# A change to a kernel

A Trainium2 kernel in raw Bass. Each change is traced through the code before it is run; then its result is given, and at the end why.

## The inputs

From the reference program:

~~~python
kernel_name = 'mk_audio_tower_d1_tok_audfeat4096_r4_b67b80'
~~~

The reference program's inputs, by name, type and shape:

~~~text
x: float32 [32, 256, 256]
L0_tok_W_proj: float32 [1024, 1024]
L0_tok_b_proj: float32 [1024]
L0_tok_ln_g: float32 [1024]
L0_tok_ln_b: float32 [1024]
L0_tok_W_wgen: float32 [1024, 40]
L0_tok_b_wgen: float32 [40]
L0_tok_W_ff: float32 [1024, 1024]
L0_tok_b_ff: float32 [1024]
L0_attn_w_qkv: float32 [1536, 1024]
L0_attn_b_qkv: float32 [1536]
L0_attn_w_o: float32 [1024, 512]
L0_attn_b_o: float32 [1024]
L0_ffn_up: float32 [16, 64, 256]
L0_ffn_down: float32 [16, 256, 64]
L0_ffn_perm: int32 [1024]
~~~

## The kernel

This version passes the check below. Parts that the changes do not touch are left out, as marked.

~~~python
import concourse.bass as bass
from concourse import mybir
from contextlib import ExitStack
BATCH, FRAMES, CHANNELS, STRIDE = 32, 256, 256, 4
SEQ = FRAMES // STRIDE
D = CHANNELS * STRIDE
TOKENS = BATCH * SEQ
P = 128
KB = D // P
N = 512
CH = TOKENS // N
TILES = N // P
# ... lines 13 to 27 left out
def audio_tower(nc, x_t, w_proj, w_ff, w_gen, w_qkv_t, w_o_t, up, down, vecs, perm, *outs):
# ... lines 29 to 37 left out
    with ctx:
# ... lines 39 to 104 left out
        fo = [place(f"fo{i}", [P, N], F32, at)
# ... lines 106 to 149 left out
        w_ld = [sem(f"w_ld{i}") for i in range(RAW)]
        ff_used = sem("ff_used")
        w_hi = sem("w_hi")
        w_lo_v = sem("w_lo_v")
        w_lo_g = sem("w_lo_g")
# ... lines 155 to 160 left out
        ln_sum, ln_vac, ln_mean, ln_d, ln_sq, ln_var, ln_std, ln_rstd = (
            sem(s) for s in ("ln_sum", "ln_vac", "ln_mean", "ln_d", "ln_sq", "ln_var", "ln_std", "ln_rstd"))
        st_copied, mean_st, rstd_st, mean3_ok = sem("st_copied"), sem("mean_st"), sem("rstd_st"), sem("mean3_ok")
# ... lines 164 to 180 left out
        vs_ld, vs_hi, vs_lo, vs_used, o_mm, o_ev = (
            sem(s) for s in ("vs_ld", "vs_hi", "vs_lo", "vs_used", "o_mm", "o_ev"))
# ... lines 183 to 190 left out
        def since(e, s, c, per, k):
            if isinstance(c, int):
                if c * per + k > 0:
                    e.wait_ge(s, c * per + k)
            else:
                e.wait_ge(s, c * per + k)
# ... lines 197 to 204 left out
        def weight_units():
            units = []
            for half in range(2):
                for k in range(KB):
                    cols = slice(half * N, half * N + N)
                    units.append((w_proj[k * P:(k + 1) * P, cols], wp_h[:, k, cols], wp_l[:, k, cols], "v"))
            for half in range(2):
                for k in range(KB):
                    cols = slice(half * N, half * N + N)
                    units.append((w_ff[k * P:(k + 1) * P, cols], wf_h[:, k, cols], wf_l[:, k, cols],
                                  "v" if half == 0 and k < 4 else "g"))
            for k in range(KB):
                units.append((w_qkv_t[k * P:(k + 1) * P, 2 * PART:3 * PART], wv_h[:, k, :], wv_l[:, k, :], "v",
                              wv_r[:, k, :], k // 2 + 1))
            for k in range(KB):
                for col, h, l, who, r, dead in ((0, wq_h, wq_l, "g" if k < 4 else "v", wq_r, k // 2 + 1),
                                                (1, wk_h, wk_l, "v", wk_r, k + 1)):
                    units.append((w_qkv_t[k * P:(k + 1) * P, col * PART:(col + 1) * PART],
                                  h[:, k, :], l[:, k, :], who, r[:, k, :], dead))
            for half in range(2):
                for k in range(PAIRS):
                    cols = slice(half * N, half * N + N)
                    units.append((w_o_t[k * P:(k + 1) * P, cols], wo_h[:, k, cols], wo_l[:, k, cols], "g",
                                  wo_r[:, k, cols], None))
            return units
        units = weight_units()
        U_PROJ, U_FF, U_V, U_QK, U_O, U_END = 0, 16, 32, 40, 56, 64
        lo_before = [[sum(1 for u in units[:n] if u[3] == who) for n in range(len(units) + 1)] for who in "vg"]
        def one_seq(x, s):
            return x.rearrange("p (t s q) -> p s t q", s=2, q=SEQ)[:, s]
        def cv_out(n, h, s):
            return bank[cv_banks(n, h)[s]][:, 0:N // 2].rearrange("p (t q) -> p t q", q=SEQ)
        def wait_units(e, upto):
            if lo_before[0][upto]:
                e.wait_ge(w_lo_v, lo_before[0][upto])
            if lo_before[1][upto]:
                e.wait_ge(w_lo_g, lo_before[1][upto])
        def raw_load(e, u):
            src, _, _, _, raw, dead = units[u]
            if dead is None:
                e.wait_ge(v_mm, 4 * CH)
            elif dead == KB:
                e.wait_ge(ff_mm, 8 * CH)
            else:
                e.wait_ge(ff_used, dead)
            if u - RAW >= U_V:
                who = 0 if units[u - RAW][3] == "v" else 1
                e.wait_ge((w_lo_v, w_lo_g)[who], lo_before[who][u - RAW + 1])
            e.dma_start(raw, src).then_inc(w_ld[(u - U_V) % RAW], 16)
        def unit_landed(e, u):
            if u >= U_V:
                i = (u - U_V) % RAW
# ... lines 257 to 264 stand in the diff
            e.dma_start(stage[:, u % 4, :], src).then_inc(w_ld[u % 4], 16)
        def slot_count(u):
# ... lines 267 to 272 stand in the diff
            st, h, _ = unit_views(u)
            act.activation(h, st, ACT.Copy).then_inc(w_hi, 1)
        def unit_lo(e, u):
            e.wait_ge(w_hi, u + 1)
            unit_landed(e, u)
            st, h, l = unit_views(u)
            e.tensor_tensor(l, st, h.bitcast(F32), ALU.subtract)\
             .then_inc(w_lo_v if units[u][3] == "v" else w_lo_g, 1)
        def split3(pe, o, w_hl, x_hl, start, stop):
            (wh, wl), (xh, xl) = w_hl, x_hl
            pe.matmul(o, wh, xh, start=start, stop=False)
            pe.matmul(o, wh, xl, start=False, stop=False)
            return pe.matmul(o, wl, xh, start=False, stop=stop)
        def ln_sum_pool(g, L, blk):
            g.tensor_tensor(acc[:, :], blk(0), blk(1), ALU.add).then_inc(ln_sum, 1)
            for k in range(2, KB):
                since(g, ln_sum, L, 7, k - 1)
                g.tensor_tensor(acc[:, :], acc[:, :], blk(k), ALU.add).then_inc(ln_sum, 1)
        def ln_mean_pe(pe, L):
            since(pe, ln_sum, L, 7, 7)
            since(pe, ln_std, L - 1, 1, 1)
            pe.matmul(bank[LN_BANK][:, :], mean_w[:, :], acc[:, :], start=True, stop=True).then_inc(ln_mean, 1)
        def ln_center_dve(v, L, k, src, dst):
            if k == 0:
                since(v, ln_mean, L, 1, 1)
            v.tensor_tensor(dst, src, bank[LN_BANK][:, :], ALU.subtract).then_inc(ln_d, 1)
        def ln_square_act(act, L, k, d):
            since(act, ln_d, L, 8, k + 1)
            if k >= 2:
                since(act, ln_vac, L, 7, max(1, k - 2))
            act.activation(squares(L)[:, k % 2, :], d, ACT.Square).then_inc(ln_sq, 1)
        def squares(L):
            return sq0 if isinstance(L, int) and L in (CH - 1, CH) else sq
        def ln_var_add(g, L, k):
            since(g, ln_sq, L, 8, k + 1)
            if k > 1:
                since(g, ln_vac, L, 7, k - 1)
            t, at = (sq8, k) if L >= 3 * CH - 2 else (squares(L), k % 2)
            g.tensor_tensor(vacc[:, :], t[:, 0, :] if k == 1 else vacc[:, :], t[:, at, :],
                            ALU.add).then_inc(ln_vac, 1)
        def ln_var_pool(g, L):
            for k in range(1, KB):
                ln_var_add(g, L, k)
        def ln_var_pe(pe, L):
            since(pe, ln_vac, L, 7, 7)
            since(pe, ln_d, L, 8, 8)
            pe.matmul(bank[LN_BANK][:, :], mean_w[:, :], vacc[:, :], start=True, stop=True).then_inc(ln_var, 1)
        def ln_std_act(act, L, last_scale):
            since(act, ln_var, L, 1, 1)
            last_scale(act)
            act.activation(rstd[:, :], bank[LN_BANK][:, :], ACT.Sqrt, bias=eps[:, 0:1]).then_inc(ln_std, 1)
        def ln_rstd_dve(v, L):
            since(v, ln_std, L, 1, 1)
            v.reciprocal(rstd[:, :], rstd[:, :]).then_inc(ln_rstd, 1)
            since(v, ln_rstd, L, 1, 1)
        def stat_sum_pool(g, L, k, blk):
            if k > 1:
                since(g, ln_sum, L, 7, k - 1)
            g.tensor_tensor(acc[:, :], blk(0) if k == 1 else acc[:, :], blk(k), ALU.add).then_inc(ln_sum, 1)
        def stat_copy_act(act, L, S):
            since(act, mean_st, S - 1, 16, 16)
            since(act, ln_d, L - 1, 8, 8)
            since(act, ln_mean, L, 1, 1)
            act.activation(mean_t[:, :], bank[LN_BANK][:, :], ACT.Copy).then_inc(st_copied, 1)
# ... lines 337 to 342 stand in the diff
                since(e, ln_vac, L, 7, max(1, k - 2))
            dst = sq8[:, k, :] if L >= 3 * CH - 2 else sq[:, k % 2, :]
            e.tensor_tensor(dst, src, mean_t[:, :], ALU.subtract).then_inc(ln_d, 1)
        def stat_square_act(act, L, k):
            since(act, ln_d, L, 8, k + 1)
            d = sq8[:, k, :] if L >= 3 * CH - 2 else sq[:, k % 2, :]
            act.activation(d, d, ACT.Square).then_inc(ln_sq, 1)
        def stat_mean_pe(pe, L, b=LN_BANK):
            since(pe, ln_sum, L, 7, 7)
            pe.matmul(bank[b][:, :], mean_w[:, :], acc[:, :], start=True, stop=True).then_inc(ln_mean, 1)
        def stat_var_pe(pe, L, S, b=LN_BANK):
            since(pe, ln_vac, L, 7, 7)
            since(pe, st_copied, S, 1, 1)
            for t in range(TILES):
                mm = pe.matmul(bank[b][:, t:t + 1], vacc[:, t * P:(t + 1) * P], mean_w[:, 0:1],
                               start=True, stop=True)
            mm.then_inc(ln_var, 1)
        def row_var_pe(pe, L, b):
            since(pe, ln_vac, L, 7, 7)
            pe.matmul(bank[b][0:1, :], mean_w[:, 0:1], vacc[:, :], start=True, stop=True).then_inc(ln_var, 1)
        def stat_std_act(act, L):
            b = LN_BANK
            since(act, ln_var, L, 1, 1)
            since(act, rstd_st, L - 1, 16, 16)
            since(act, sm5, L - 1, 8, 1)
            act.activation(rstd4[:, :], bank[b][:, 0:TILES], ACT.Sqrt, bias=eps[:, 0:1]).then_inc(ln_std, 1)
        def turned(n, step):
            return 16 * (CH - 1 + 3 * n + step)
        def row_std_act(act, L, b):
            n = L - 2 * CH
            since(act, ln_var, L, 1, 1)
            act.wait_ge(rstd_st, turned(n, 0))
            act.activation(srow[:, :], bank[b][0:1, :], ACT.Sqrt, bias=eps[0:1, 0:1]).then_inc(ln_std, 1)
        def stat_recip_dve(v, L):
            if L < CH:
                since(v, ln_std, L, 1, 1)
            else:
                v.wait_ge(rstd_st, turned(L - 2 * CH, 2))
            v.reciprocal(rstd4[:, :], rstd4[:, :]).then_inc(ln_rstd, 1)
        block = ctx.enter_context(nc.Block())
        @block.sync
        def _(sp):
            for k in range(KB):
                unit_load(sp, U_PROJ + k)
                sp.dma_start(xs[:, k, :], x_t[k * P:(k + 1) * P, 0:N]).then_inc(a_ld[k], 16)
            for k in range(KB):
                unit_load(sp, U_PROJ + KB + k)
                if k == SMALL_AFTER:
                    sp.dma_start(vec[:, :], vecs).then_inc(const_ld, 16)
                    sp.dma_start(rows[:, :], perm).then_inc(const_ld, 16)
# ... lines 393 to 397 left out
            for u in range(U_FF, U_FF + 4):
                unit_load(sp, u)
# ... lines 400 to 403 left out
            def stat_store(S, i):
                if i == 0:
                    sp.wait_ge(st_copied, S + 1)
                    sp.dma_start(stat_s[S, 0:1, :], mean_t[0:1, :]).then_inc(mean_st, 16)
                else:
                    sp.wait_ge(ln_rstd, S + 1)
                    sp.dma_start(stat_s[S, 1].rearrange("(t p) -> p t", p=P), rstd4[:, :],
                                 allow_slow_non_contiguous=True).then_inc(rstd_st, 16)
            def a_store(c, g):
                sp.wait_ge(a_ev, c * KB + 4 * g + 4)
                sp.dma_start(h0_s[c, :, g * 4 * N:(g + 1) * 4 * N],
                             ho[:, 4 * g:4 * g + 4, :]).then_inc(a_st[g], 16)
            def b_load(n):
                for g in range(2):
                    sp.wait_ge(a_st[g], 16 * (n + 1))
                if n == 1:
                    sp.wait_ge(a_mm, CH * KB)
                    sp.wait_ge(cv_mm, LOAD_AFTER)
                elif n == 2:
                    sp.wait_ge(yt_mm, KB * n)
                sp.dma_start(db[n][:, :, :], h0_s[n]).then_inc(b_ld[n], 16)
                if n < CH - 1:
                    sp.wait_ge(mean_st, 16 * (n + 1))
                    sp.wait_ge(rstd_st, 16 * (n + 1))
                    if n > 0:
                        sp.wait_ge(y_scaled, KB * n)
                    sp.dma_start(mt[:, :], stat_s[n, 0].partition_broadcast(P)).then_inc(b_ld[n], 16)
                    sp.dma_start(rt[:, :], stat_s[n, 1].partition_broadcast(P)).then_inc(b_ld[n], 16)
            def band_skew(n):
                sp.wait_ge(sm5, n * 8 + 8)
                sp.wait_ge(band_zeroed, 16 * min(n + 2, CH))
                for s in range(2):
                    for tap in range(TAPS):
                        at = (s * SEQ_ROWS + tap) * LINE
                        dst = band_s[n][at:at + SEQ * (LINE + UNITS)].rearrange("(q n) -> q n", q=SEQ)[:, 0:UNITS]
                        sp.dma_start(dst, wk5[s * SEQ:(s + 1) * SEQ, tap, :]).then_inc(skewed, 16)
            def band_load(n):
                sp.wait_ge(skewed, 160 * (n + 1))
                if n == 0:
                    sp.wait_ge(band_zeroed, 16 * CH)
                elif n == 1:
                    sp.wait_ge(a_mm, CH * KB)
                else:
                    sp.wait_ge(ar_ev, n * KB)
                dst = band0 if n == 0 else band
                for s in range(2):
                    at = (s * SEQ_ROWS + TAPS - 1) * LINE
                    sp.dma_start(dst[s * SEQ:(s + 1) * SEQ, :, :],
                                 band_s[n][at:at + SEQ * LINE].rearrange("(r n) -> r n", r=SEQ))\
                      .then_inc(band_ld[n % 2], 16)
            for c in range(CH):
                if c + 1 < CH:
                    a_load(c + 1)
                    band_zero(c + 1)
                if c == CH - 1:
                    b_load(0)
                    band_load(0)
# ... lines 461 to 476 stand in the diff
                    sp.wait_ge(ff_add, 8 * c + m - 1)
                sp.dma_start(res[:, m % 2, :], h0_s[c, :, m * N:(m + 1) * N]).then_inc(res_ld[m % 2], 16)
            def ff_store(c, m):
                sp.wait_ge(ff_add, 8 * c + m + 1)
                sp.dma_start(h1_s[c, :, m * N:(m + 1) * N], fo[m % 4][:, :]).then_inc(fo_st[m % 4], 16)
            def c_load(n):
                if n == 0:
                    sp.wait_ge(yt_mm, KB * (CH - 1))
                else:
                    sp.wait_ge(xc_lo, n * KB)
                for i in range(4):
                    sp.wait_ge(fo_st[i], 16 * 2 * (n + 1))
                sp.dma_start(dc[:, :, :], h1_s[n]).then_inc(c_ld, 16)
            for c in range(CH):
                if c == 1:
                    b_load(2)
                    band_load(2)
                res_load(c, 0)
                res_load(c, 1)
                if c == 2:
                    band_skew(3)
                    band_load(3)
                for m in range(KB):
                    if c == CH - 1:
                        for u in {4: range(U_V, U_QK), 6: range(U_QK, U_QK + 2), 7: range(U_QK + 2, U_QK + 4)}.get(m, ()):
                            raw_load(sp, u)
                    ff_store(c, m)
                    if m == 5 and c == CH - 2:
                        c_load(0)
                    if m + 2 < KB:
                        res_load(c, m + 2)
            for u in range(U_QK + 4, U_O):
                raw_load(sp, u)
            c_load(1)
            def vs_load(c):
                if c == 0:
                    sp.wait_ge(xc_sc, 8 * CH)
                elif c == 1:
                    sp.wait_ge(qk_mm, 8 * CH)
                else:
                    sp.wait_ge(vs_lo, 4 * c)
                sp.wait_ge(vo_st, 16 * 4 * (c + 1))
                sp.dma_start((vs0 if c == 0 else vs)[:, :, :], vals_s[c]).then_inc(vs_ld, 16)
            def h2_load(c):
                if c == 0:
                    sp.wait_ge(qk_mm, 8 * CH)
                elif c == 1:
                    sp.wait_ge(pv_mm, PAIRS * CH)
                else:
                    sp.wait_ge(ln_d, 8 * (2 * CH + c - 1))
# ... lines 527 to 565 left out
            def d_stat_load(n):
                sp.wait_ge(mean_st, 16 * (CH + n))
# ... lines 568 to 574 left out
            for c in range(CH):
# ... lines 576 to 585 left out
                for g in range(2):
                    sp.wait_ge(o_ev, 8 * c + 4 * g + 4)
# ... lines 588 to 602 left out
        def _(g):
# ... lines 604 to 633 left out
            for u in range(U_FF + 4, U_V):
                unit_lo(g, u)
            def b_add(c, m):
                since(g, ff_ev, c, 8, m + 1)
                since(g, res_ld[m % 2], c, 64, 16 * (m // 2 + 1))
                g.tensor_tensor(fo[m % 4][:, :], fo[m % 4][:, :], res[:, m % 2, :], ALU.add).then_inc(ff_add, 1)
# ... lines 640 to 662 left out
            for u in range(U_V, U_O):
                if units[u][3] == "g":
# ... lines 665 to 674 left out
            def o_sum(c):
                for k in range(1, SUM_SPLIT if c in (0, CH - 1) else 1):
                    g.wait_ge(o_ev, 8 * c + k + 1)
# ... lines 678 to 705 left out
                    ln_var_pool(g, 2 * CH + c - 1)
                o_sum(c)
            for s in range(CH * KB + 1):
                for i, steps in enumerate(CENTERS):
                    for k in steps.get(s - 2, ()):
                        if k > 0:
                            ln_var_add(g, 3 * CH - 2 + i, k)
                if s > 0:
                    scatter((s - 1) // KB, (s - 1) % KB)
                n, k = divmod(s - GATHER_AFTER, KB)
                if 0 <= n < CH - 2:
                    gather(n + 2, [k])
        @block.scalar
        def _(act):
            def a_high(c, k):
                since(act, a_ld[k], c, 16, 16)
                released(act, c - 1, k, KB, a_used, a_mm)
                act.activation(xa_h[:, k, :], xs[:, k, :], ACT.Copy).then_inc(a_hi, 1)
            for k in range(KB):
                unit_hi(act, U_PROJ + k)
                a_high(0, k)
            for k in range(KB):
                unit_hi(act, U_PROJ + KB + k)
            def a_evac(c, ms):
                for m in ms:
                    since(act, a_st[m // 4], c, 16, 0)
                    if c > 0:
                        act.wait_ge(ln_d, 8 * (c - 1) + m + 1)
                        act.wait_ge(yr_lo, 8 * (c - 1) + m + 1)
                    act.wait_ge(a_mm, 8 * c + m + 1)
                    act.activation(ho[:, m, :], bank[m][:, :], ACT.Identity,
                                   bias=vec[:, B_PROJ + m:B_PROJ + m + 1]).then_inc(a_ev, 1)
            def y_high(n, k, src):
                since(act, yr_used, n, 8, k - 1)
                act.activation(yr_h[:, k % 2, :], src[:, k, :], ACT.Copy).then_inc(yr_hi, 1)
            def gate_logits(n):
                since(act, yr_used, n, 8, 8)
                since(act, lgt_mm, n - 1, 1, 1)
                act.activation(lg[:, :], bank[7][0:2 * LOGITS, :], ACT.Copy).then_inc(lg_ev, 1)
            def gate_exp(n):
                since(act, sm5, n, 8, 4)
                act.activation(lg5[:, :, :], lg5[:, :, :], ACT.Exp).then_inc(exp5, 1)
            def turn_evac(n, h):
                since(act, yt_mm, n, 8, h + 1)
                since(act, cv_mm, n, 8, h - 1)
                act.activation(yt[:, h % 2, :], bank[YT_BANKS[h % 2]][:, :], ACT.Copy).then_inc(yt_ev, 1)
            def conv_high(n, h):
                since(act, cv_mm, n, 8, h + 1)
                for s in range(2):
                    act.activation(one_seq(cv_h[:, h, :], s), cv_out(n, h, s), ACT.Copy).then_inc(cv_hi, 1)
# ... lines 756 to 761 stand in the diff
                since(act, y_scaled, n, 8, k + 1)
                act.activation(db[n][:, k, :], db[n][:, k, :], ACT.Identity,
                               bias=vec[:, LN_B + k:LN_B + k + 1]).then_inc(y_b, 1)
            def y_late(k):
                act.wait_ge(yr_lo, 8 * (CH - 1) + k + 1)
                act.activation(db_late[:, k, :], db_late[:, k, :], ACT.Identity, scale=vec[:, LN_G + k:LN_G + k + 1],
                               bias=vec[:, LN_B + k:LN_B + k + 1]).then_inc(y_b, 1)
            def a_stats(n):
                y_high(n, 0, ho)
                y_high(n, 1, ho)
                y_high(n, 2, ho)
                stat_copy_act(act, n, n)
                for k in range(KB):
                    stat_square_act(act, n, k)
                    if k + 3 < KB:
                        y_high(n, k + 3, ho)
            def a_step(c):
                if c > 0:
                    a_stats(c - 1)
                a_evac(c, A_GROUPS[0])
                if c == 0:
                    act.wait_ge(wg_cent, 2)
                    act.activation(wg[:, :, 0, :], wgs[:, :, :], ACT.Copy).then_inc(wg_hi, 1)
                else:
                    gate_logits(c - 1)
                    stat_std_act(act, c - 1)
                    gate_exp(c - 1)
                a_evac(c, A_GROUPS[1])
                for k in range(KB - 1 if c + 1 < CH else 0):
                    a_high(c + 1, k)
                if c == CH - 1:
                    act.wait_ge(a_lo, KB * CH)
                    for k in range(KB):
                        y_base(0, k)
                        if k % 2 == 0:
                            unit_hi(act, U_FF + k // 2)
                a_evac(c, A_GROUPS[2])
                if c + 1 < CH:
                    a_high(c + 1, KB - 1)
            act.wait_ge(const_ld, 32)
            for c in range(CH):
                a_step(c)
            for h in range(CONV_HEADS + 1):
                if h < CONV_HEADS:
                    turn_evac(0, h)
                if h > 0:
                    conv_high(0, h - 1)
            act.wait_ge(ln_mean, CH)
            act.activation(mean3[:, :], bank[MEAN_BANK][:, :], ACT.Copy).then_inc(mean3_ok, 1)
            for i in range(2):
                act.wait_ge(a_st[i], 16 * CH)
            for u in range(U_FF + 4, U_FF + 8):
                act.wait_ge(ln_d, 8 * (CH - 1) + u - U_FF - 3)
# ... lines 815 to 828 left out
            def b_step(c, ahead):
                first = c == 0
                if first:
                    for k in range(4):
                        unit_hi(act, U_FF + 8 + k)
                    act.wait_ge(ln_d, 8 * CH)
                    for k in range(4):
                        unit_hi(act, U_FF + 12 + k)
                        if k < 3:
                            y_base(1, k)
                    act.wait_ge(mean_st, 16 * (CH - 1))
                    act.wait_ge(ln_vac, 7 * (CH - 1))
# ... lines 841 to 868 left out
                if not ahead:
                    for k in range(4):
                        act.wait_ge(ff_used, 4 + k // 2 + 1)
                        unit_hi(act, U_V + k)
# ... lines 873 to 907 left out
            for u in range(U_V + 4, U_O):
# ... lines 909 to 919 left out
                    act.activation(vs_h[:, k, :], src[:, k, :], ACT.Copy).then_inc(vs_hi, 1)
            c_values(0, range(TILES))
            c_qk(0, 0)
            def c_step(c, ahead):
                later = not (isinstance(c, int) and c == 0)
                c_softmax_exp(c, 0)
                if ahead and not later:
                    c_squares(c + 1, range(5))
                if later:
                    c_vals(c - 1, PAIRS - 1)
                    c_values(c, range(TILES))
                if ahead and later:
                    c_squares(c + 1)
                c_qk(c, 1)
                c_pt(c, 0)
                if ahead and not later:
                    c_squares(c + 1, range(5, KB))
                c_softmax_exp(c, 1)
                if not ahead:
                    for u in range(U_O, U_O + 4):
                        unit_hi(act, u)
                    vs_high(0, range(PAIRS))
                if ahead:
                    c_std(c + 1)
                c_qk(c, 2)
                c_vals(c, 0)
                c_pt(c, 1)
                c_softmax_exp(c, 2)
                if ahead:
                    for k in range(KB - 1):
                        xc_high(c + 1, k)
                c_qk(c, 3)
                if ahead:
                    xc_high(c + 1, KB - 1)
                c_vals(c, 1)
                if not ahead:
                    for u in range(U_O + 4, U_END):
                        unit_hi(act, u)
                c_pt(c, 2, PT_BANK if ahead else PT_LAST)
                c_softmax_exp(c, 3)
                if ahead:
                    c_qk(c + 1, 0)
                c_vals(c, 2)
                c_pt(c, 3, PT_BANK if ahead else PT_LAST)
                if not ahead:
                    c_vals(c, 3, PV_LAST)
            chunks(act, 0, CH - 1, lambda c: c_step(c, True))
            c_step(CH - 1, False)
            for c in range(CH):
                if c > 0:
                    L = 2 * CH + c - 1
# ... lines 971 to 982 stand in the diff
                    act.wait_ge(up_mm, 4 * (b - RING) + 4)
                act.activation(dd_h[:, b % RING, :], dd[:, b % KB, :], ACT.Copy).then_inc(xd_hi, 1)
            def gelus(c, a):
                for i in range(FFB):
                    act.wait_ge(up_mm, 32 * c + 4 * a + i + 1)
                    if 8 * c + a > 1:
                        act.wait_ge(g_used, 4 * (8 * c + a - 2) + i + 1)
                    act.activation(gt[a % 2][:, i, :], bank[i][:, :], ACT.Gelu).then_inc(gelu_ok, 1)
            L = 3 * CH - 1
            for s in range(CH * KB):
                gelus(s // KB, s % KB)
                if s in UP_AT:
                    half = slice(4 * UP_AT.index(s), 4 * UP_AT.index(s) + 4)
                    act.wait_ge(up_ld, 32)
                    act.activation(up_h[:, half, :], up_f[:, half, :], ACT.Copy).then_inc(w_hi, 1)
                if SPLIT_FROM <= s + RING - 1 < CH * KB:
                    xd_high(s + RING - 1)
                for i, steps in enumerate(CENTERS):
                    for k in steps.get(s - 1, ()):
                        stat_square_act(act, L - 1 + i, k)
                if s == VAR_AT[0] + 1:
                    row_std_act(act, L - 1, FF_VAR_BANK)
                    stat_copy_act(act, L, 2 * CH - 2)
                if s == VAR_AT[1] + 1:
                    row_std_act(act, L, FF_VAR_BANK)
        @block.vector
        def _(v):
            def a_low(c, k):
                since(v, a_hi, c, 8, k + 1)
                v.tensor_tensor(xa_l[:, k, :], xs[:, k, :], xa_h[:, k, :].bitcast(F32),
                                ALU.subtract).then_inc(a_lo, 1)
            for k in range(KB):
                unit_lo(v, U_PROJ + k)
                a_low(0, k)
            for k in range(KB):
                unit_lo(v, U_PROJ + KB + k)
            v.wait_ge(wg_ok, 16)
            v.wait_ge(const_ld, 32)
            for k in range(KB):
                v.tensor_scalar(out=wgs[:, k, :], in0=wg_raw[:, k, :], scalar1=vec[:, LN_G + k:LN_G + k + 1],
                                scalar2=None, op0=ALU.mult).then_inc(wg_ok, 1)
            v.wait_ge(wg_mm, 1)
            v.tensor_tensor(ccol[0:LOGITS, :], bank[7][0:LOGITS, 64:65], vec[0:LOGITS, B_GEN:B_GEN + 1],
                            ALU.add).then_inc(wg_cent, 1)
            v.wait_ge(wg_ok, 16 + KB)
            v.tensor_tensor(wgs[:, :, :], wgs[:, :, :], bank[7][:, 0:LOGITS].unsqueeze(1).to_broadcast([P, KB, LOGITS]),
                            ALU.subtract).then_inc(wg_cent, 1)
            v.wait_ge(wg_cent, 1)
            v.wait_ge(masks_ok, 15)
            v.tensor_scalar(out=diagc[0:LOGITS, :], in0=ident[0:LOGITS, 0:LOGITS], scalar1=ccol[0:LOGITS, 0:1],
                            scalar2=None, op0=ALU.mult).then_inc(wg_cent, 1)
# ... lines 1034 to 1132 left out
            def ff_low(i):
                v.wait_ge(yt_mm, 2 * i + 2)
                unit_lo(v, U_FF + i)
# ... lines 1136 to 1144 left out
            def b_step(c):
                if c == 0:
                    v.wait_ge(mean3_ok, 1)
                    v.wait_ge(a_mm, 8 * CH)
                    for k in LATE_ORDER:
                        v.tensor_tensor(db_late[:, k, :], ho[:, k, :], mean3[:, :], ALU.subtract).then_inc(ln_d, 1)
# ... lines 1151 to 1225 left out
            for u in range(U_V, U_V + 16):
                if units[u][3] == "v":
                    unit_lo(v, u)
            for u in range(U_V + 16, U_O):
                if units[u][3] == "v":
# ... lines 1231 to 1268 left out
            def o_evac(c, ms):
                for m in ms:
                    v.wait_ge(o_ld[c % 2][m // 4], 16 * (c // 2 + 1))
                    v.wait_ge(o_mm, 8 * c + m + 1)
                    v.scalar_tensor_tensor(out=h2[c % 2][:, m, :], in0=bank[m][:, :],
                                           scalar=vec[:, B_O + m:B_O + m + 1], in1=h2[c % 2][:, m, :],
                                           op0=ALU.add, op1=ALU.add).then_inc(o_ev, 1)
            def o_sum(c, ms):
                for m in ms:
                    v.wait_ge(o_ev, 8 * c + m + 1)
# ... lines 1279 to 1301 left out
            def up_low(i):
# ... lines 1303 to 1305 left out
                v.tensor_tensor(up_l[:, half, :], up_f[:, half, :], up_h[:, half, :].bitcast(F32),
                                ALU.subtract).then_inc(w_lo_v, 1)
# ... lines 1308 to 1358 left out
        def _(pe):
# ... lines 1360 to 1449 left out
            def conv(n, h):
# ... lines 1451 to 1453 left out
                elif h == 0:
# ... lines 1455 to 1468 left out
            def ff_group(c, g, k):
# ... lines 1470 to 1472 left out
                if isinstance(c, int) and c == 0 and g < 2:
                    wait_units(pe, U_FF + KB * g + k + 1)
# ... lines 1475 to 1482 left out
            def b_step(c, ahead):
# ... lines 1484 to 1505 left out
                elif ahead:
# ... lines 1507 to 1527 left out
            def c_values(c, ts, beside=None):
                if c == 0:
                    pe.wait_ge(ff_ev, 8 * (CH - 1) + TILES)
                elif 2 in ts:
# ... lines 1532 to 1536 left out
                for k in range(KB):
                    since(pe, xc_lo, c, 8, k + 1)
                    if isinstance(c, int) and c == 0:
                        wait_units(pe, U_V + k + 1)
# ... lines 1541 to 1548 left out
            def c_qk(c, m, beside=None):
# ... lines 1550 to 1554 left out
                elif m == 0:
# ... lines 1556 to 1593 left out
                        since(pe, v_ev, c, 4, 4)
                    for u in range(TILES // 2):
                        at = j * N // 2 + u * P
                        mm = pe.transpose(bank[b][:, at:at + P], pr[:, j, u * P:(u + 1) * P], ident[:, :])
                mm.then_inc(pt_mm, 1)
            def c_mix(c, m, banks=PV_BANK):
                since(pe, pt_ev, c, 4, m + 1)
                since(pe, vo_ev, c, 8, 2 * m)
                since(pe, v_ev, c, 4, 4)
                halves = [slice(HEAD * j, HEAD * j + HEAD) for j in range(2)]
                for t in range(TILES):
                    for j in range(2):
                        col = m * P + j * HEAD
                        for s in range(2):
                            mm = pe.matmul(bank[banks[s]][halves[j], t * SEQ:(t + 1) * SEQ],
                                           vv[halves[s], t, col:col + HEAD], pt[halves[s], j, t * SEQ:(t + 1) * SEQ],
                                           start=True, stop=True)
                mm.then_inc(pv_mm, 1)
            def c_step(c, ahead):
                later = not (isinstance(c, int) and c == 0)
                if not later:
                    ln_mean_pe(pe, c + 1 + CH)
                c_scores(c, 0)
                if later:
                    c_values(c, (0, 1), lambda: c_mix(c - 1, 3))
                    c_values(c, (2, 3))
                if ahead and later:
                    ln_mean_pe(pe, c + 1 + CH)
                c_qk(c, 1)
                c_turn(c, 0)
                c_scores(c, 1)
                c_qk(c, 2, (lambda: ln_var_pe(pe, c + 1 + CH)) if ahead else None)
                c_turn(c, 1)
                c_mix(c, 0)
                c_scores(c, 2)
                c_qk(c, 3)
                c_turn(c, 2, PT_BANK if ahead else PT_LAST)
                c_mix(c, 1)
                c_scores(c, 3)
                if ahead:
                    c_qk(c + 1, 0)
                    c_turn(c, 3)
                    c_mix(c, 2)
            c_values(0, range(TILES))
            c_qk(0, 0)
            chunks(pe, 0, CH - 1, lambda c: c_step(c, True))
            c_step(CH - 1, False)
            def o_group(c, g, k):
                ms = A_GROUPS[g]
                if c == 0 and g < 2:
# ... lines 1644 to 1650 stand in the diff
                if g == 0:
                    since(pe, vs_lo, c, 4, k + 1)
                for m in ms:
                    cols = slice(m * P, (m + 1) * P)
                    mm = split3(pe, bank[m][:, :], (wo_h[:, k, cols], wo_l[:, k, cols]),
                                (vs_h[:, k, :], vs_l[:, k, :]), k == 0, k == PAIRS - 1)
                    if k == PAIRS - 1:
                        mm.then_inc(o_mm, 1)
                if g == 2 and k < PAIRS - 1:
                    mm.then_inc(vs_used, 1)
            for k in range(PAIRS):
                o_group(0, 0, k)
            c_mix(CH - 1, 2)
            c_turn(CH - 1, 3, PT_LAST)
            pe.wait_ge(vo_ev, 8 * CH - 2)
            o_group(0, 1, 0)
            o_group(0, 1, 1)
            pe.wait_ge(o_ev, PV_LAST[1] + 1)
            c_mix(CH - 1, 3, PV_LAST)
            o_group(0, 1, 2)
            o_group(0, 1, 3)
            pe.wait_ge(vo_ev, 8 * CH)
            for c in range(CH):
                for g in range(2 if c == 0 else 0, 3):
                    for k in range(PAIRS):
                        o_group(c, g, k)
# ... lines 1677 to 1684 stand in the diff
                    if 8 * c + a < SPLIT_FROM:
                        since(pe, xd_sc, c, 8, a + 1)
                    else:
                        pe.wait_ge(xd_lo, 8 * c + a - SPLIT_FROM + 1)
                        pe.wait_ge(w_lo_v, lo_before[0][U_END] + 2)
                since(pe, gelu_ok, c, 32, 4 * a + 2 * blk - 2)
                cols = slice(blk * P, (blk + 1) * P)
                halves = [slice(FF_IN * j, FF_IN * (j + 1)) for j in range(2)]
                b = (8 * c + a) % RING
                if 8 * c + a < SPLIT_FROM:
                    for j, r in enumerate(halves):
                        mm = pe.matmul(bank[2 * blk + j][:, :], up_f[r, a, cols], dd[r, a, :], start=True, stop=True)
                else:
                    for j, r in enumerate(halves):
                        pe.matmul(bank[2 * blk + j][:, :], up_h[r, a, cols], dd_h[r, b, :], start=True, stop=False)
                    for j, r in enumerate(halves):
                        pe.matmul(bank[2 * blk + j][:, :], up_h[r, a, cols], dd_l[r, a, :], start=False, stop=False)
                    for j, r in enumerate(halves):
                        mm = pe.matmul(bank[2 * blk + j][:, :], up_l[r, a, cols], dd_h[r, b, :], start=False, stop=True)
                mm.then_inc(up_mm, 2)
            def ff_down(c, a, i):
                head, blk = i % 2, i // 2
                if i == 0 and 8 * c + a > 1:
                    pe.wait_ge(d_ev, 8 * c + a - 1)
                side = slice(FF_IN * head, FF_IN * (head + 1))
                pe.wait_ge(gelu_ok, 32 * c + 4 * a + i + 1)
                pe.matmul(bank[4 + a % 2][side, :], dn_f[:, FFB * a + 2 * head + blk, :], gt[a % 2][:, i, :],
                          start=blk == 0, stop=blk == 1).then_inc(g_used, 1)
            pe.wait_ge(o_ev, 8 * (CH - 1) + 4)
            pe.wait_ge(up_ld, 32)
            pe.wait_ge(dn_ld, 64)
            for blk in range(2):
                ff_up(0, 0, blk)
            pe.wait_ge(o_ev, 8 * (CH - 1) + 6)
            for s in range(CH * KB):
                c, a = divmod(s, KB)
                if s + 1 < CH * KB:
                    for blk in range(2):
                        ff_up((s + 1) // KB, (s + 1) % KB, blk)
                for i in range(FFB):
                    ff_down(c, a, i)
                if s == VAR_AT[0]:
                    pe.wait_ge(o_ev, 8 * CH)
                for i in range(2):
                    if s == VAR_AT[i]:
                        row_var_pe(pe, 3 * CH - 2 + i, FF_VAR_BANK)
                if s == VAR_AT[0]:
                    stat_mean_pe(pe, 3 * CH - 1)
A_GROUPS = [(0, 1, 2), (3, 4, 5), (6, 7)]
YT_BANKS, CV_BANKS = (0, 2), ((3, 4), (6, 7))
SMALL_AFTER, LOAD_AFTER, FIRST_LOW = 2, 4, 6
MEAN_AFTER, MEAN_BANK = 7, 5
LATE_ORDER = (0, 2, 4, 6, 1, 3, 5, 7)
# ... lines 1738 to 1744 stand in the diff
WARM, WARM_BANK = 12, 7
RING, SPLIT_FROM, UP_AT = 4, 16, (5, 6)
RAW = 9
LOW_FIRST = 5
PREP_AFTER, GATHER_AFTER = 4, 5
def cv_banks(n, h):
    return CV_BANKS[h % 2 if n == 0 else 0]
def kernel(**inputs):
    import numpy as np
    import concourse.bacc as bacc
    from concourse.bass_utils import run_bass_kernel_spmd
    a = {k: np.asarray(v) for k, v in inputs.items()}
    def cols(v):
        return v.reshape(-1, P).T
    arrays = {
        "x_t": a["x"].reshape(TOKENS, D).T,
        "w_proj": a["L0_tok_W_proj"],
        "w_ff": a["L0_tok_W_ff"],
        "w_gen": a["L0_tok_W_wgen"],
        "w_qkv_t": a["L0_attn_w_qkv"].T,
        "w_o_t": a["L0_attn_w_o"].T,
        "up": a["L0_ffn_up"],
        "down": a["L0_ffn_down"],
        "vecs": np.concatenate([cols(a["L0_tok_b_proj"]), cols(a["L0_tok_ln_g"]), cols(a["L0_tok_ln_b"]),
                                cols(a["L0_tok_b_ff"]), cols(a["L0_attn_b_o"]), cols(a["L0_attn_b_qkv"]),
                                cols(np.pad(a["L0_tok_b_wgen"], (0, P - LOGITS)))], axis=1),
        "perm": cols(a["L0_ffn_perm"]),
    }
    nc = bacc.Bacc("TRN2", target_bir_lowering=False, num_devices=1)
    given, args = {}, []
    for name, v in arrays.items():
        v = np.ascontiguousarray(v)
        given[name] = v
        args.append(nc.dram_tensor(name, v.shape, mybir.dt.from_np(v.dtype), kind="ExternalInput").ap())
    for c in range(CH):
        args.append(nc.dram_tensor(f"out_{c}", (D, N), mybir.dt.float32, kind="ExternalOutput").ap())
    audio_tower(nc, *args)
    r = run_bass_kernel_spmd(nc, [given], core_ids=[0])
    got = np.stack([r.results[0][f"out_{c}"].T for c in range(CH)])
    return np.ascontiguousarray(got).reshape(BATCH, SEQ, D)
~~~

## The check

Each version is built for the chip and then run in the instruction-level simulator with its race detector on. The run must end, and the outputs must be finite and agree with the reference within bounds. A version can fail by a data race, a semaphore race, a deadlock, NaN or inf, wrong values, a read of memory that it has not written, or a refusal by the build. The simulator fills memory that was never written with NaN and refuses most reads of bytes that still belong to an earlier tile.

## Change 1, to the kernel above

~~~diff
--- before.py
+++ after.py
@@ -257,8 +257,14 @@
                 e.wait_ge(w_ld[i], 16 * ((u - U_V) // RAW + 1 + (U_V // 4 if i < 4 else 0)))
             else:
                 e.wait_ge(w_ld[u % 4], slot_count(u))
+        def unit_early(e, i):
+            e.wait_ge(w_ld[i], slot_count(U_FF + i))
+            e.dma_start(fo[i][:, :], units[U_FF + 4 + i][0]).then_inc(w_ld[i], 16)
         def unit_load(e, u):
-            if u >= 4:
+            if U_FF + 8 <= u < U_FF + 12:
+                e.wait_ge(w_lo_v, lo_before[0][u - 7])
+                e.wait_ge(w_ld[u % 4], slot_count(u - 4))
+            elif u >= 4:
                 who = 0 if units[u - 4][3] == "v" else 1
                 e.wait_ge((w_lo_v, w_lo_g)[who], lo_before[who][u - 3])
             src = units[u][0]
@@ -267,6 +273,8 @@
             return 16 * (u // 4 + 1)
         def unit_views(u):
             raw = units[u][4] if u >= U_V else stage[:, u % 4, :]
+            if U_FF + 4 <= u < U_FF + 8:
+                raw = fo[u - U_FF - 4][:, :]
             return raw, units[u][1], units[u][2]
         def unit_hi(act, u):
             unit_landed(act, u)
@@ -337,6 +345,8 @@
         def stat_center(e, L, S, k, src):
             if k == 0:
                 since(e, st_copied, S, 1, 1)
+            if 2 * CH < L < 3 * CH - 2 and k < 2:
+                since(e, ln_vac, L - 1, 7, 7 if k else 6)
             if L == 3 * CH - 1:
                 since(e, ln_vac, L - 1, 7, max(1, k))
             elif L < 3 * CH - 2 and k >= 2:
@@ -461,16 +471,20 @@
                 if c > 0:
                     stat_store(c - 1, 0)
                     stat_store(c - 1, 1)
+                    if c == CH - 1:
+                        sp.wait_ge(ln_vac, 7 * c)
+                        sp.wait_ge(ln_d, 8 * c)
+                        sp.wait_ge(mean_st, 16 * c)
+                        for i in range(4):
+                            unit_early(sp, i)
                     band_skew(c - 1)
                 a_store(c, 0)
                 a_store(c, 1)
-            for u in range(U_FF + 4, U_FF + 6):
-                unit_load(sp, u)
             b_load(1)
-            for u in range(U_FF + 6, U_FF + 10):
+            for u in range(U_FF + 8, U_FF + 12):
                 unit_load(sp, u)
             band_load(1)
-            for u in range(U_FF + 10, U_V):
+            for u in range(U_FF + 12, U_V):
                 unit_load(sp, u)
             def res_load(c, m):
                 if 8 * c + m >= 2:
@@ -756,6 +770,8 @@
             def ff_relu(c, m):
                 since(act, ff_mm, c, 8, m + 1)
                 since(act, fo_st[m % 4], c, 32, 16 * (m // 4))
+                if c == 0 and m < 4:
+                    act.wait_ge(w_lo_g, lo_before[1][U_FF + 8])
                 act.activation(fo[m % 4][:, :], bank[m][:, :], ACT.Relu,
                                bias=vec[:, B_FF + m:B_FF + m + 1]).then_inc(ff_ev, 1)
             def y_base(n, k):
@@ -971,12 +987,12 @@
                     if c == 1:
                         act.wait_ge(vo_st, 64 * CH)
                     stat_copy_act(act, L, CH + c - 2)
+                    if c > 1:
+                        row_std_act(act, L - 1, VAR_BANK)
                     for k in range(KB if c < CH - 1 else 0):
                         stat_square_act(act, L, k)
                 if c + 1 < CH:
                     vs_high(c + 1, range(PAIRS))
-                if 0 < c < CH - 1:
-                    row_std_act(act, L, VAR_BANK)
             def xd_high(b):
                 act.wait_ge(xd_sc, b + 1)
                 if b >= SPLIT_FROM + RING:
@@ -1644,7 +1660,7 @@
                     wait_units(pe, U_O + PAIRS * g + k + 1)
                 if k == 0 and c > 0:
                     pe.wait_ge(o_ev, 8 * (c - 1) + ms[-1] + 1)
-                if k == 0 and g == 1 and c > 1:
+                if k == 0 and g == 2 and c > 1:
                     pe.wait_ge(ln_std, 2 * CH + c - 1)
                 if k == 0 and g == 2 and c > 0:
                     pe.wait_ge(st_copied, CH + c - 1)
@@ -1677,8 +1693,7 @@
                         if c > 0 and (g, k) == (0, 2):
                             pe.wait_ge(o_ev, 8 * c)
                             stat_mean_pe(pe, 2 * CH + c - 1)
-                        if c > 1 and (g, k) == (0, 1):
-                            pe.wait_ge(o_ev, 8 * (c - 1) + VAR_BANK + 1)
+                        if c > 1 and (g, k) == (0, 2):
                             row_var_pe(pe, 2 * CH + c - 2, VAR_BANK)
             def ff_up(c, a, blk):
                 if blk == 0:
@@ -1738,7 +1753,7 @@
 PT_BANK, PT_LAST = 2, 6
 PV_BANK, PV_LAST = (7, 3), (7, 0)
 SUM_SPLIT = 5
-VAR_BANK = 3
+VAR_BANK = 7
 CENTERS = ({0: (0, 1), 1: (2, 3), 2: (4, 5), 3: (6, 7)},
            {8: (0, 1), 9: (2, 3), 10: (4, 5), 11: (6, 7)})
 VAR_AT, FF_VAR_BANK = (6, 14), 7
~~~

### Trace

**Step 1. Hunks, in order.** Constants: CH=4, KB=8, N=512, P=128, U_FF=16, U_V=32.
- New `unit_early`: DMA of units 20..23 into `fo[0..3]`, on `w_ld[i]`.
- `unit_load`: units 24..27 get new waits on `w_lo_v` and `w_ld`.
- `unit_views`: units 20..23 read `fo` instead of `stage`.
- `stat_center`: extra `ln_vac` wait for 8 < L < 10, so L=9 only, k=0,1.
- SP A loop: at c=3, three waits and four early loads. Later loads become 24..27, then 28..31.
- `ff_relu`: wait on `w_lo_g` for c=0, m<4.
- ScalarE D loop: `row_std_act` moves from the end of trip c to trip c+1, after `stat_copy_act`.
- `o_group`: the `ln_std` wait moves from g=1 to g=2.
- PE: `row_var_pe` moves from (0,1) to (0,2), and its `o_ev` wait is dropped.
- `VAR_BANK` 3 becomes 7.

**Step 2. Counts on `w_ld`.** Each slot i receives units i, i+4, ..., i+28. `unit_early` waits `slot_count(16+i)` = 16*(4+1) = 80, then adds 16, giving 96. `unit_landed(20+i)` wants 16*(5+1) = 96. Unit 24 waits `slot_count(20)` = 96 before its DMA, so only one DMA per slot semaphore is in flight. The Trainium skill's DMA page warns that two DMAs sharing a semaphore can satisfy a wait early; these waits remove that overlap. The slot total is still 8*16=128, which the raw units assume with `U_V // 4` = 8.

**Step 3. Is a stage slot overwritten while read?** Unit 24 takes slot 0, last held by unit 16, as unit 20 now bypasses it. The wait is `lo_before[0][17]` = 17 on `w_lo_v`. Units 0..19 are all "v", so 17 means that the low pass of unit 16 is done; that pass waits `w_hi`, so ScalarE's read is done too. Unit 27 waits `lo_before[0][20]` = 20, which is unit 19. Unit 28 takes the `elif`: unit 24 is "g", and `lo_before[1][25]` = 5 counts units 20..24. All slots are protected.

**Step 4. Who reads and overwrites `fo`?** Unit 20's high pass reads `fo[0]` after `w_ld[0]` >= 96. GpSimd's `unit_lo` waits `w_hi` and the landing, and increments `w_lo_g`. The next writer is `ff_relu(0, m)`, now waiting `lo_before[1][24]` = 4, which is units 20..23. Later chunks follow in ScalarE order. The operand is a [128,512] F32 SBUF tile, legal for ScalarE and GpSimd, and the DMA shape agrees with `w_proj`-style slices of [128,512].

**Step 5. What was in the bytes of `fo` before?** `place(..., at)` shares addresses, and the list of `at` is left out. The old ScalarE guard in `b_step` is visible: `mean_st` >= 16*(CH-1) = 48 and `ln_vac` >= 21. These fit `mean_t` and `sq` as earlier owners. The early loads wait `ln_vac` >= 21, `ln_d` >= 24, `mean_st` >= 48. The first means that all L=2 squares were added; the second, that all L=2 centers read `mean_t`; the third, that its store ended. L=3 and L=4 use `sq0` through `squares`, and L=3 uses `mean3`. The printed lines show no uncovered owner; one owned elsewhere cannot be excluded.

**Step 6. Can SP stall at c=3?** `stat_store(2, 0)` is issued just before, so `mean_st` reaches 48. `ln_vac` 21 and `ln_d` 24 need `a_stats(2)`, ScalarE's first work in `a_step(3)`. `w_ld` 80 needs units 16..19, issued before the loop. None of these needs SP's following `band_skew` or `a_store`. Later, unit 27 needs `ff_low(3)`, which waits `yt_mm` 8: chunk 0 turns, which do not need `band_load(1)`. Unit 28 needs `w_lo_g` 5, and ScalarE converts unit 24 before its `ln_d` wait of 32. No cycle is visible.

**Step 7. Does `row_var_pe` collide in bank 7?** At c=2, (g,k)=(0,2), PE waits `o_ev` >= 16, then `stat_mean_pe(9)`, then `row_var_pe(8, 7)`. The last reader of bank 7 is `o_evac(1, 7)`, whose count is 8+7+1 = 16. At c=3 the wait is 24. The dropped wait is therefore subsumed. `LN_BANK` is not printed; at `VAR_AT[0]` the passing code writes FF_VAR_BANK=7 and `LN_BANK` back to back, before ScalarE reads the first, so it must differ from 7. FF groups hold 0..5, leaving 6.

The next writer of bank 7 is `o_group(2, 2, 0)`, waiting `ln_std` >= 8+2-1 = 9; `row_std_act(8)` raises it to 9. At c=3 the number is 10. The PSUM page's rule of guarding by bank holds. Group g=1 holds banks 3..5 and no longer needs the wait.

**Step 8. Is `vacc` overwritten before the matmul reads it?** Pool's `ln_var_add(9, 1)` writes `vacc` after `ln_sq` >= 74. ScalarE's squares for L=9 stand after `row_std_act(8)`, which waits `ln_var` >= 9, which follows the matmul. For L=10, the squares run in the FF loop, after `row_std_act(9)`. Ordered.

**Step 9. The moved ordering of `sq`.** Formerly `stat_copy_act(9)` came after `row_std_act(8)`, so `st_copied` implied the L=8 sums were done. That is lost. The new wait for L=9: k=0 wants 8*7+6 = 62, k=1 wants 63. Slot 0 last held k=6, whose add makes 62; slot 1 held k=7, making 63. Exact. For L=10 the target is `sq8`; should it share bytes with `sq`, `o_evac(3, 6)` already follows `o_group(3, 2, 0)`, which waits `ln_std` 10 and hence `ln_vac` 70. VectorE's centers are keyed to FF steps, presumably later; the lines are left out.

**Step 10. Deadlock in the D loop?** At c=2 ScalarE: `stat_copy_act(9)` wants `mean_st` 64 (store of S=3, copied at c=1) and `ln_mean` 10. PE issues mean 9, then var 8, needing only L=8 sums from squares done at c=1. `row_std_act(8)` wants `rstd_st` 48, long met. Then squares 9 wait center 9, which wants `st_copied` and `ln_vac` 63, both met. At c=3 `row_std_act(9)` wants `rstd_st` 96, the finished turning of n=0; formerly ScalarE wanted it earlier. The places of `stat_recip_dve` and the SP row stores are left out; row statistics now come after all eight evacuations of the previous chunk rather than four, so a hidden early wait could stall. Nothing printed shows one.

**Step 11. Weighing.** Every printed count agrees with its new use. The riskiest new access is the early DMA into `fo`; it closes by `sp.wait_ge(ln_vac, 7 * c)` with its two neighbours before, and by `act.wait_ge(w_lo_g, lo_before[1][U_FF + 8])` after. Residual risk is a hidden earlier owner of `fo` (a race), then a stall in D. The forecast is a pass.

Verdict before the run: it passes the check (chance of passing: 77 in 100).

### Result

The version passed the check.

## Why change 1 passed

A near version failed with a data race:

~~~text
RaceCondition: Single-core race (core 0)
WRITE(sq_75) without proper synchronization with prior op READ(sq_75) which is Pool instruction #223, but this WRITE is only synchronized with Pool instructions through #222.
Prior Instruction I-1298 :  PL TensorTensor wait:S[ln_vac]>=61 out=[dt.float32@vacc_76_set:[[512, 128], [1, 512]]] in=[dt.float32@vacc_76_set:[[512, 128], [1, 512]], dt.float32@sq_75_set:[[1024, 128], [1, 512]]] op=AluOpType.add  update:S[ln_vac]++1
[cut]
~~~

From that version to this one:

~~~diff
--- before.py
+++ after.py
@@ -346,4 +346,6 @@
             if k == 0:
                 since(e, st_copied, S, 1, 1)
+            if 2 * CH < L < 3 * CH - 2 and k < 2:
+                since(e, ln_vac, L - 1, 7, 7 if k else 6)
             if L == 3 * CH - 1:
                 since(e, ln_vac, L - 1, 7, max(1, k))
~~~

The place that the near version breaks is the shared `sq` buffer in the output-projection loop. ScalarE used to run `row_std_act` at the end of trip c, before the next `stat_copy_act`. It waited `ln_var`, and `row_var_pe` waits `ln_vac`, so `st_copied` for L=9 implied that all 63 sums were done. The change puts `stat_copy_act(act, L, CH + c - 2)` first on ScalarE and, on PE, moves `row_var_pe` behind `stat_mean_pe`, so `st_copied` no longer proves that.

The new wait restores the order. The condition `2 * CH < L < 3 * CH - 2` admits L=9 only. For k=0 it asks for 7*8+6 = 62, for k=1 7*8+7 = 63.

The near version lacks just these two lines. Its message names I-1298, which waits `S[ln_vac]>=61`: that is `ln_var_add` with L=8, k=6, reading `sq` slot 0 and raising the count to 62. The writer is cut off, but the two missing lines act only on `stat_center` for L=9, and slot 0 there is k=0; ScalarE's square of that slot already follows `row_std_act(8)` and so count 63. The new k=0 wait is exactly that 62.

The deciding rule, stated by the message, is that a write must be synchronized with the prior read on another engine; the counts come from the code. The early loads into `fo` have the `ln_vac`, `ln_d` and `mean_st` waits before them and the `w_lo_g` wait in `ff_relu` after; which earlier tiles the first three guard rests on the address list that is left out. No chip run is shown.

The trace in hindsight. The forecast was right. Step 9 decided it: it saw that `st_copied` lost its implication and recounted 62 and 63, and 62 is the count left by the very read the near version's message names (wait 61, count 62 after it). Step 5 leaned on the left-out address list of `fo`, step 9 on the unprinted VectorE centers of the later phase, and step 10 on the unprinted row stores and `stat_recip_dve`. The pass settles the hidden-owner doubt and the stall doubt for the simulator; it settles nothing about a chip.

To carry over. When a change moves an instruction whose wait implicitly proved a shared buffer free, list what the later semaphore used to imply, and check that a new wait reaches the count left by the last read of each slot.
